# A change to a kernel

A Trainium2 kernel in raw Bass. Each change is traced through the code before it is run; then its result is given, and at the end why.

## The inputs

From the reference program:

~~~python
kernel_name = 'mk_dlrm_tower_d1_rec_r8_6635b7'
~~~

The reference program's inputs, by name, type and shape:

~~~text
r_dense_x: float32 [2048, 128]
ids: int32 [2048, 26]
tbl_0: float32 [125000, 128]
tbl_1: float32 [1000, 128]
tbl_2: float32 [12500, 128]
tbl_3: float32 [12500, 128]
tbl_4: float32 [12500, 128]
tbl_5: float32 [1000, 128]
tbl_6: float32 [12500, 128]
tbl_7: float32 [1250, 128]
tbl_8: float32 [1000, 128]
tbl_9: float32 [12500, 128]
tbl_10: float32 [1250, 128]
tbl_11: float32 [1250, 128]
tbl_12: float32 [1000, 128]
tbl_13: float32 [1000, 128]
tbl_14: float32 [1000, 128]
tbl_15: float32 [1250, 128]
tbl_16: float32 [12500, 128]
tbl_17: float32 [12500, 128]
tbl_18: float32 [12500, 128]
tbl_19: float32 [1250, 128]
tbl_20: float32 [1250, 128]
tbl_21: float32 [1000, 128]
tbl_22: float32 [1250, 128]
tbl_23: float32 [1250, 128]
tbl_24: float32 [1000, 128]
tbl_25: float32 [1000, 128]
W_top1: float32 [479, 512]
b_top1: float32 [512]
W_top2: float32 [512, 256]
b_top2: float32 [256]
W_top3: float32 [256, 1]
~~~

## The kernel

This version passes the check below.

~~~python
from contextlib import ExitStack
import numpy as np
import concourse.bass as bass
from concourse import mybir
P = 128
B = 2048
D = 128
NF = 27
DENSE = 26
QUAD = 32
SPG = P // QUAD
GROUPS = P // SPG
TILES = B // P
BT = 4
NB = TILES // BT
SB = BT * P
ONEHOT = [1, 5, 8, 12, 13, 14, 21, 24, 25]
GATHERED = [f for f in range(26) if f not in ONEHOT]
NG = len(GATHERED)
NO = len(ONEHOT)
OH_ROWS = 1000
OH_K = 8
OH_P = OH_ROWS // OH_K
OH_SPLIT = 112
TCH = 4
TF = (NG + TCH - 1) // TCH
GC = 4
CG = GROUPS // GC
GS = 2
IDB = 3
IR, IW = 3, 172
NS = 4
NX = 1
NA = NO - NX
ND = 1 + NO - NS
COLUMN_OF = GATHERED + ONEHOT[NA:] + ONEHOT[NO - NS:NA] + [DENSE] + ONEHOT[:NO - NS]
NPAIR = NF * (NF - 1) // 2
HALF = (NF - 1) // 2
TOP = NF - HALF
PITCH = NF + HALF
ZK = 3
ZP = NPAIR // ZK
H1, H2 = 512, 256
M1, M2 = H1 // P, H2 // P
F32 = mybir.dt.float32
F32R = mybir.dt.float32r
I32 = mybir.dt.int32
ALU = mybir.AluOpType
ACT = mybir.ActivationFunctionType
JOBS = [(b, 0, SB) for b in range(NB - 1)] + [(NB - 1, 0, 2 * P), (NB - 1, 2 * P, 3 * P)]
TAIL_JOB = (NB - 1, SB - P, SB)
def pair_order():
    return [(g, (g + k) % NF) for g in range(NF) for k in range(1, HALF + 1)]
def top1_row_order():
    first = {}
    for i in range(NF):
        for j in range(i + 1, NF):
            first[(i, j)] = len(first)
    rows = []
    for a, b in pair_order():
        i, j = sorted((COLUMN_OF[a], COLUMN_OF[b]))
        rows.append(first[(i, j)])
    return rows + list(range(NPAIR, NPAIR + D))
def tile_steps(t):
    b, u = divmod(t, BT)
    last = b == NB - 1
    T = [("T", t, c) for c in range(TF)]
    G = [("G", t, c) for c in range(GC)]
    Z = [("Z", t - 1)]
    PL = [("P", t + 1)] if t + 1 < TILES else []
    O = [("O", b + 1, m) for m in range(NO)]
    def L(job):
        return [("L", job, 1, m) for m in range(M1)] + [("L", job, 2, m) for m in range(M2)] + [("L", job, 3, 0)]
    def halves(m, h):
        return [("H", b + 1, m, h)]
    J = L(b - 1) if b else []
    N, E = L(NB - 1), L(NB)
    if t == 0:
        A = [("O", 0, m) for m in range(NA)]
        S = [("S", m) for m in range(NA)]
        return (S[0:4] + A[0:1] + S[4:5] + A[1:2] + S[5:6] + T[0:1] + A[2:3] + S[6:7] + T[1:2] + A[3:4] + S[7:8]
                + T[2:3] + A[4:5] + T[3:4] + A[5:6] + T[4:5] + A[6:8] + [("P", 0)] + O[0:1] + G[0:1] + PL + G[1:2] + O[1:2] + G[2:4])
    if t == TILES - 1:
        return T[0:1] + N[4:5] + T[1:2] + N[5:6] + T[2:3] + Z + T[3:4] + N[6:7] + E[0:3] + T[4:5] + E[3:4] + G + E[4:5]
    if last and u == 0:
        return T[0:4] + Z + T[4:5] + J[0:2] + G[0:1] + PL + G[1:2] + J[2:3] + G[2:4]
    if last and u == 1:
        return T[0:2] + J[3:4] + T[2:3] + Z + T[3:5] + J[4:5] + G[0:1] + PL + G[1:2] + J[5:6] + G[2:4]
    if last:
        return T[0:2] + J[6:7] + T[2:3] + Z + T[3:5] + N[0:2] + G[0:1] + PL + G[1:2] + N[2:4] + G[2:4]
    if u == 0:
        return T[0:2] + O[0:1] + T[2:3] + Z + T[3:4] + J[0:1] + T[4:5] + O[1:2] + G[0:1] + PL + G[1:2] + J[1:2] + G[2:4]
    if u == 1 and b == 0:
        return T[0:2] + O[2:3] + T[2:3] + Z + T[3:5] + halves(3, 0) + G[0:1] + PL + G[1:2] + halves(3, 1) + G[2:4]
    if u == 1:
        return T[0:2] + J[2:3] + T[2:3] + O[2:3] + T[3:5] + J[3:4] + Z + G[0:1] + PL + G[1:2] + O[3:4] + G[2:4]
    if u == 2 and b == 0:
        return T[0:4] + Z + O[4:5] + T[4:5] + halves(5, 0) + G[0:1] + PL + G[1:2] + halves(5, 1) + G[2:4]
    if u == 2:
        return T[0:2] + J[4:5] + T[2:4] + Z + T[4:5] + O[4:5] + G[0:1] + PL + G[1:2] + O[5:6] + G[2:4]
    if b == 0:
        return T[0:3] + O[6:7] + T[3:4] + Z + O[7:8] + T[4:5] + halves(8, 0) + G[0:2] + halves(8, 1) + G[2:3] + PL + G[3:4]
    return T[0:2] + J[5:6] + T[2:3] + O[6:7] + T[3:4] + Z + T[4:5] + O[7:8] + J[6:7] + G[0:2] + O[8:9] + G[2:3] + PL + G[3:4]
def beside(step):
    return step[0] == "L" and step[1] >= NB - 2 and step[3] % 2 == 1
END = [("Z", TILES - 1), ("L", NB, 2, 1), ("L", NB, 3, 0)]
TAIL = [("L", 1, m) for m in range(M1)] + [("L", 2, m) for m in range(M2)] + [("L", 3, 0)]
def bank_uses():
    steps = [s for t in range(TILES) for s in tile_steps(t) if s[0] in "ZL"] + END
    return [s for s in steps if not beside(s)], [s for s in steps if beside(s)]
BACK_INDEX, PROD_INDEX = [{s: i for i, s in enumerate(uses)} for uses in bank_uses()]
def onehots_of(t):
    return [s[:3] for s in tile_steps(t) if (s[0] == "O" and s[1] > 0) or (s[0] == "H" and s[3] == 0)]
def ahead_of(t):
    return (2, 1, 2, 1) if t == 0 else (0, 6, 0, 0) if t + 1 < TILES and onehots_of(t + 1) else (0, 0, 0, 0)
def order_of(b, m):
    return NO * b + m - NX * (b > 0)
NP = NO * NB - NX
def build(nc, dense_t, ids, ids_t, w1, b1, w2, b2, w3, out, tables):
    with ExitStack() as ctx:
        def sb(name, shape, dt=F32):
            return ctx.enter_context(nc.sbuf_tensor(name, shape, dt))
        def psum(name, shape):
            return ctx.enter_context(nc.psum_tensor(name, shape, F32))
        def sem(name):
            return ctx.enter_context(nc.semaphore(name))
        ct = sb("ct", [P, 2, GROUPS, SPG, QUAD])
        gat = sb("gat", [P, GS, NG, D])
        idx = sb("idx", [P, TILES, NG + NX], I32)
        idb = sb("idb", [P, IDB, IR, IW + 1], I32)
        tab_hi = sb("tab_hi", [P, NO, OH_K, D], F32R)
        tab_lo = sb("tab_lo", [P, NO, OH_K, D], F32R)
        ring = sb("ring", [P, OH_K, IR * IW], F32R)
        oh = sb("oh", [P, 2, ND, SB])
        oh_last = sb("oh_last", [P, NS, SB])
        rowid_i = sb("rowid_i", [P, OH_K], I32)
        rowid = sb("rowid", [P, OH_K])
        ident = sb("ident", [P, P])
        z1_flat = sb("z1", [P, GROUPS * NF])
        z1 = z1_flat[:, :].rearrange("p (g f) -> p g f", f=NF)
        zc = z1_flat[:, 0:NPAIR]
        z2 = sb("z2", [P, NF, PITCH])
        zt = sb("zt", [P, ZK, SB])
        w1z = sb("w1z", [P, ZK, H1])
        w1d = sb("w1d", [P, H1])
        w2s = sb("w2s", [P, M1, H2])
        w3s = sb("w3s", [P, M2])
        b1s = sb("b1s", [P, M1])
        b2s = sb("b2s", [P, M2])
        h1 = sb("h1", [P, M1, SB])
        h2 = sb("h2", [P, M2, SB])
        front = psum("front", [P, 2, TCH, P])
        prod = psum("prod", [P, SB])
        gram = psum("gram", [P, 4, SB])
        back = psum("back", [P, SB])
        tail_banks = [front[:, i, :, :].rearrange("p f s -> p (f s)") for i in range(2)]
        tail_banks += [gram[:, i, :] for i in range(4)]
        tail_banks += [front[:, 0, 1:TCH, :].rearrange("p f s -> p (f s)")]
        ids_in = sem("ids_in")
        id_rows_in = sem("id_rows_in")
        rows_ready = sem("rows_ready")
        spread = sem("spread")
        spread_copied = sem("spread_copied")
        ids_rest_in = sem("ids_rest_in")
        dense_in = [sem(f"dense_in{i}") for i in range(2)]
        gathered = [[sem(f"gathered{i}_{c}") for c in range(TF)] for i in range(GS)]
        idb_in = [sem(f"idb_in{i}") for i in range(IDB)]
        table_in = [sem(f"table_in{m}") for m in range(NO)]
        weights_in = sem("weights_in")
        rowid_made = sem("rowid_made")
        ident_zeroed = sem("ident_zeroed")
        ident_ready = sem("ident_ready")
        rowid_ready = sem("rowid_ready")
        pads_ready = sem("pads_ready")
        hi_ready = sem("hi_ready")
        halves_copied = sem("halves_copied")
        lo_ready = sem("lo_ready")
        transposed = sem("transposed")
        front_free = sem("front_free")
        built = sem("built")
        used = sem("used")
        prod_free = sem("prod_free")
        placed = sem("placed")
        gram_done = sem("gram_done")
        gram_act = sem("gram_act")
        gram_dve = sem("gram_dve")
        z1_turned = sem("z1_turned")
        z2_wrapped = sem("z2_wrapped")
        pairs_ready = sem("pairs_ready")
        back_done = sem("back_done")
        back_free = sem("back_free")
        beside_done = sem("beside_done")
        tail_done = sem("tail_done")
        tail_free = sem("tail_free")
        y_ready = sem("y_ready")
        y_out = sem("y_out")
        def fill_columns(t, c):
            part = (c + TF - 1) % TF if t < BT else c
            return range(part * TCH, min((part + 1) * TCH, NG))
        def extra(t, c):
            return NX if t < BT and c == 0 else 0
        def extra_rows(t, e):
            return oh_last[:, e, t * D:(t + 1) * D]
        def gathers_landed(t, c):
            return sum(len(fill_columns(i, c)) + extra(i, c) for i in range(t % GS, t + 1, GS))
        def raw_table(m):
            if m < 2:
                return gat[0:OH_P, GS - 1, m * OH_K:(m + 1) * OH_K, :].rearrange("p i d -> p (i d)")
            if m < 5:
                return oh[0:OH_P, 1, 2 * (m - 2):2 * (m - 1), :].rearrange("p e s -> p (e s)")
            if m < 6:
                return oh_last[0:OH_P, NX:NX + 2, :].rearrange("p e s -> p (e s)")
            if m < 8:
                return h1[0:OH_P, 2 * (m - 6):2 * (m - 5), :].rearrange("p m s -> p (m s)")
            return zt[0:OH_P, 0:2, :].rearrange("p k s -> p (k s)")
        id_rows = idb[0:NA, 0, :, :].rearrange("p r c -> p (r c)")[:, 0:SB]
        id_rows_f = tab_lo[0:NA, NO - 1, 0:BT, :].rearrange("p k s -> p (k s)")
        pick_row = tab_hi[0:NA, NO - 1, 0:NA, :]
        ids_homes = [h2[:, 0, :], h2[:, 1, :], zt[:, 2, :]]
        def spread_ids(m):
            return gram[:, m % 2, :]
        def table_half(h):
            return gram[0:OH_P, 2 + h, :]
        def gram_bank(n):
            return gram[:, n % 4, 0:CG * NF].rearrange("p (i f) -> p i f", f=NF)
        def products_home(b, m):
            return oh[:, b % 2, 1 + m, :] if m < NO - NS else oh_last[:, (m + NX - (NO - NS)) % NS, :]
        yrow = h1[0:1, 0, :]
        block = ctx.enter_context(nc.Block())
        @block.sync
        def _(sp):
            def load_idb(n):
                b, m = divmod(n + NX, NO)
                if n >= NA + IDB:
                    sp.wait_ge(built, OH_K * (n - IDB + 1))
                src = ids_t[m:m + 1, b * IR * IW:(b + 1) * IR * IW].rearrange("a (r c) -> a r c", r=IR)
                sp.dma_start(idb[:, n % IDB, :, 0:IW], src.to_broadcast([P, IR, IW])).then_inc(idb_in[n % IDB], 16)
            def load_dense(b):
                sp.dma_start(oh[:, b % 2, 0, :], dense_t[:, b * SB:(b + 1) * SB]).then_inc(dense_in[b % 2], 16)
            def store(job, columns):
                b, lo, hi = columns
                sp.wait_ge(y_ready, job + 1)
                sp.dma_start(out[b * SB + lo:b * SB + hi, :].rearrange("s a -> a s"), yrow[0:1, lo:hi]
                             ).then_inc(y_out, 16)
            sp.dma_start(idx[:, 0, :], ids[:, 0:NG + NX]).then_inc(ids_in, 16)
            sp.dma_start(id_rows, ids_t[0:NA, 0:SB]).then_inc(id_rows_in, 16)
            for m in range(NO):
                src = tables[ONEHOT[m]].rearrange("(p k) d -> p (k d)", k=OH_K)
                for lo, hi in ((0, OH_SPLIT), (OH_SPLIT, OH_P)):
                    sp.dma_start(raw_table(m)[lo:hi, :], src[lo:hi, :]).then_inc(table_in[m], 16)
                if m == 1:
                    sp.dma_start(idx[:, 1:TILES, :], ids[:, NG + NX:].rearrange("p (t f) -> p t f", f=NG + NX)
                                 ).then_inc(ids_rest_in, 16)
            sp.wait_ge(rows_ready, 2)
            for n in range(NA, NA + IDB):
                load_idb(n)
            load_dense(0)
            sp.dma_start(w1z[0:ZP, :, :], w1[0:NPAIR, :].rearrange("(k p) n -> p k n", p=ZP)).then_inc(weights_in, 16)
            sp.dma_start(w1d[:, :], w1[NPAIR:NPAIR + D, :]).then_inc(weights_in, 16)
            sp.dma_start(w2s[:, :, :], w2.rearrange("(k p) n -> p k n", p=P)).then_inc(weights_in, 16)
            with nc.allow_non_contiguous_dma(reason="small vectors, one element per partition"):
                sp.dma_start(w3s[:, :], w3.rearrange("(k p) n -> p (k n)", p=P)).then_inc(weights_in, 16)
                sp.dma_start(b1s[:, :], b1.rearrange("(k p) -> p k", p=P)).then_inc(weights_in, 16)
                sp.dma_start(b2s[:, :], b2.rearrange("(k p) -> p k", p=P)).then_inc(weights_in, 16)
            sp.wait_ge(lo_ready, NO)
            load_dense(1)
            for b in range(NB):
                for m in range(NO):
                    if order_of(b + 1, m) + IDB < NP:
                        load_idb(order_of(b + 1, m) + IDB)
                    if m == 2 and 2 <= b + 1 < NB:
                        sp.wait_ge(back_done, BACK_INDEX[("L", b - 1, 1, M1 - 1)] + 1)
                        sp.wait_ge(placed, BT * b)
                        load_dense(b + 1)
                if b > 0:
                    store(b - 1, JOBS[b - 1])
            for job in range(NB - 1, len(JOBS) - 1):
                store(job, JOBS[job])
            store(len(JOBS), (NB - 1, SB - 2 * P, SB))
            sp.wait_ge(y_out, 16 * len(JOBS))
        @block.gpsimd
        def _(pool):
            def gather(t):
                if t == GS - 1:
                    pool.wait_ge(lo_ready, 2)
                    pool.nop(nofuse=True)
                if t >= GS:
                    pool.wait_ge(transposed, TF * (t - GS + 1))
                    pool.nop(nofuse=True)
                for c in range(TF):
                    for i in fill_columns(t, c):
                        nc.gpsimd.indirect_dma_start(
                            out=gat[:, t % GS, i, :], out_offset=None, in_=tables[GATHERED[i]][:, :],
                            in_offset=bass.IndirectOffsetOnAxis(ap=idx[:, t, i:i + 1], axis=0),
                        ).then_inc(gathered[t % GS][c], 16)
                    for e, f in enumerate(ONEHOT[NA:NA + extra(t, c)]):
                        nc.gpsimd.indirect_dma_start(
                            out=extra_rows(t, e), out_offset=None, in_=tables[f][:, :],
                            in_offset=bass.IndirectOffsetOnAxis(ap=idx[:, t, NG + e:NG + e + 1], axis=0),
                        ).then_inc(gathered[t % GS][c], 16)
            nc.gpsimd.iota(rowid_i[:, :], pattern=[[1, OH_K]], base=0, channel_multiplier=OH_K).then_inc(rowid_made, 1)
            nc.gpsimd.memset(ident[:, :], 0.0).then_inc(ident_zeroed, 1)
            pool.wait_ge(ident_zeroed, 1)
            nc.gpsimd.affine_select(out=ident[:, :], in_=ident[:, :], compare_op=ALU.not_equal, fill=1.0, base=0,
                                    pattern=[[-1, P]], channel_multiplier=1).then_inc(ident_ready, 1)
            nc.gpsimd.memset(ct[:, :, :, :, NF:QUAD], 0.0).then_inc(pads_ready, 1)
            pool.wait_ge(ids_in, 16)
            pool.nop(nofuse=True)
            gather(0)
            pool.wait_ge(ids_rest_in, 16)
            pool.nop(nofuse=True)
            for t in range(1, TILES):
                gather(t)
        @block.tensor
        def _(pe):
            def transpose_fill(t, c):
                cols = fill_columns(t, c)
                pe.wait_ge(gathered[t % GS][c], 16 * gathers_landed(t, c))
                if TF * t + c >= 2:
                    pe.wait_ge(front_free, TF * t + c - 1)
                for n, col in enumerate(cols):
                    ins = nc.tensor.transpose(front[:, (TF * t + c) % 2, n, :], gat[:, t % GS, col, :], ident[:, :])
                for e in range(extra(t, c)):
                    ins = nc.tensor.transpose(front[:, (TF * t + c) % 2, len(cols) + e, :], extra_rows(t, e), ident[:, :])
                ins.then_inc(transposed, 1)
            def onehot_products(b, m, chunks=range(OH_K)):
                n = order_of(b, m)
                if n == 0:
                    pe.wait_ge(hi_ready, 1)
                    for k in range(OH_K):
                        pe.wait_ge(built, k + 1)
                        nc.tensor.matmul(prod[:, :], tab_hi[0:OH_P, m, k, :], ring[0:OH_P, k, 0:SB],
                                         start=(k == 0), stop=False)
                    pe.wait_ge(lo_ready, 1)
                    for k in range(OH_K):
                        nc.tensor.matmul(prod[:, :], tab_lo[0:OH_P, m, k, :], ring[0:OH_P, k, 0:SB],
                                         start=False, stop=(k == OH_K - 1)).then_inc(used, 1)
                    return
                if b == 0 or (b == 1 and m >= NA):
                    pe.wait_ge(hi_ready, m + 1)
                    pe.wait_ge(lo_ready, m + 1)
                if n > 0 and chunks[0] == 0:
                    pe.wait_ge(prod_free, n)
                for k in chunks:
                    pe.wait_ge(built, OH_K * n + k + 1)
                    nc.tensor.matmul(prod[:, :], tab_hi[0:OH_P, m, k, :], ring[0:OH_P, k, 0:SB],
                                     start=(k == 0), stop=False)
                    nc.tensor.matmul(prod[:, :], tab_lo[0:OH_P, m, k, :], ring[0:OH_P, k, 0:SB],
                                     start=False, stop=(k == OH_K - 1)).then_inc(used, 1)
            def spread_field(m):
                if m == 0:
                    pe.wait_ge(rows_ready, 2)
                if m >= 2:
                    pe.wait_ge(spread_copied, m - 1)
                nc.tensor.matmul(spread_ids(m), pick_row[:, m, :], id_rows_f, start=True, stop=True).then_inc(spread, 1)
            def gram_chunk(t, c):
                n = GC * t + c
                if n < 4:
                    pe.wait_ge(spread_copied, NA)
                    pe.wait_ge(lo_ready, NO)
                if c == 0:
                    pe.wait_ge(front_free, TF * (t + 1))
                    pe.wait_ge(placed, t + 1)
                    if t == 0:
                        pe.wait_ge(pads_ready, 1)
                if n >= 4:
                    pe.wait_ge(gram_dve if c % 2 else gram_act, GC // 2 * (t - 1) + c // 2 + 1)
                for i in range(CG):
                    for j in range(SPG):
                        one = ct[:, t % 2, c * CG + i, j, :]
                        ins = nc.tensor.matmul(gram_bank(n)[QUAD * j:QUAD * (j + 1), i, :], one, one[:, 0:NF],
                                               start=True, stop=True)
                ins.then_inc(gram_done, 1)
            def bank_clear(step):
                if step in PROD_INDEX:
                    pe.wait_ge(prod_free, NP + PROD_INDEX[step])
                elif BACK_INDEX[step] > 0:
                    pe.wait_ge(back_free, BACK_INDEX[step])
            def inputs_ready(job, n):
                if n == 1:
                    b, _, hi = JOBS[job]
                    pe.wait_ge(back_free, BACK_INDEX[("Z", BT * b + hi // P - 1)] + 1)
                    return
                for m in range((M1, M2)[n - 2]):
                    step = ("L", job, n - 1, m)
                    if step in PROD_INDEX:
                        pe.wait_ge(prod_free, NP + PROD_INDEX[step] + 1)
                    else:
                        pe.wait_ge(back_free, BACK_INDEX[step] + 1)
            def turn_pairs(t):
                pe.wait_ge(pairs_ready, t + 1)
                bank_clear(("Z", t))
                for k in range(ZK):
                    ins = nc.tensor.transpose(back[0:ZP, k * P:(k + 1) * P], zc[:, k * ZP:(k + 1) * ZP], ident[:, :])
                ins.then_inc(back_done, 1)
            def dense_part(bank, columns, m):
                b, lo, hi = columns
                nc.tensor.matmul(bank[:, 0:hi - lo], w1d[:, m * P:(m + 1) * P], oh[:, b % 2, 0, lo:hi], start=True, stop=False)
            def layer_block(bank, columns, n, m):
                b, lo, hi = columns
                units = slice(m * P, (m + 1) * P)
                dst = bank[:, 0:hi - lo]
                if n == 1:
                    if columns != TAIL_JOB:
                        dense_part(bank, columns, m)
                    for k in range(ZK):
                        ins = nc.tensor.matmul(dst, w1z[0:ZP, k, units], zt[0:ZP, k, lo:hi],
                                               start=False, stop=(k == ZK - 1))
                elif n == 2:
                    for k in range(M1):
                        ins = nc.tensor.matmul(dst, w2s[:, k, units], h1[:, k, lo:hi], start=(k == 0), stop=(k == M1 - 1))
                else:
                    for k in range(M2):
                        for j in range((hi - lo) // P):
                            ins = nc.tensor.matmul(bank[QUAD * j:QUAD * j + 1, 0:P], w3s[:, k:k + 1],
                                                   h2[:, k, lo + j * P:lo + (j + 1) * P],
                                                   start=(k == 0), stop=(k == M2 - 1))
                return ins
            def layer_step(job, n, m):
                if (job, n, m) == (0, 1, 0):
                    pe.wait_ge(weights_in, 16 * 6)
                bank_clear(("L", job, n, m))
                if m == 0:
                    inputs_ready(job, n)
                if beside(("L", job, n, m)):
                    layer_block(prod, JOBS[job], n, m).then_inc(beside_done, 1)
                else:
                    layer_block(back, JOBS[job], n, m).then_inc(back_done, 1)
            pe.wait_ge(ident_ready, 1)
            for t in range(TILES):
                for kind, *q in tile_steps(t):
                    if kind == "T":
                        transpose_fill(*q)
                    elif kind == "S":
                        spread_field(*q)
                    elif kind == "O":
                        onehot_products(*q)
                    elif kind == "H":
                        b, m, h = q
                        onehot_products(b, m, range(h * OH_K // 2, (h + 1) * OH_K // 2))
                    elif kind == "G":
                        gram_chunk(*q)
                    elif kind == "Z":
                        turn_pairs(*q)
                    elif kind == "L":
                        layer_step(*q)
            for m in range(M1):
                if m == 2:
                    pe.wait_ge(gram_act, GC // 2 * (TILES - 1) + 1)
                    pe.wait_ge(gram_dve, GC // 2 * (TILES - 1) + 1)
                dense_part(tail_banks[m], TAIL_JOB, m)
            turn_pairs(TILES - 1)
            layer_step(*END[1][1:])
            pe.wait_ge(back_free, BACK_INDEX[("Z", TILES - 1)] + 1)
            for m in range(M1):
                layer_block(tail_banks[m], TAIL_JOB, 1, m).then_inc(tail_done, 1)
            layer_step(*END[2][1:])
            _, lo, hi = TAIL_JOB
            for k in range(M1):
                pe.wait_ge(tail_free, k + 1)
                for m in range(M2):
                    ins = nc.tensor.matmul(tail_banks[M1 + m][:, 0:P], w2s[:, k, m * P:(m + 1) * P], h1[:, k, lo:hi],
                                           start=(k == 0), stop=(k == M1 - 1))
                    if k == M1 - 1:
                        ins.then_inc(tail_done, 1)
            for k in range(M2):
                pe.wait_ge(tail_free, M1 + k + 1)
                ins = nc.tensor.matmul(tail_banks[M1 + M2][0:1, 0:P], w3s[:, k:k + 1], h2[:, k, lo:hi],
                                       start=(k == 0), stop=(k == M2 - 1))
            ins.then_inc(tail_done, 1)
        @block.scalar
        def _(act):
            def split_high(m):
                act.wait_ge(table_in[m], 32)
                nc.scalar.copy(tab_hi[0:OH_P, m, :, :].rearrange("p k d -> p (k d)"), raw_table(m)).then_inc(hi_ready, 1)
            def copy_halves(m):
                act.wait_ge(table_in[m], 32)
                if m > 0:
                    act.wait_ge(lo_ready, m)
                for h in range(2):
                    nc.scalar.copy(table_half(h), raw_table(m)[:, h * SB:(h + 1) * SB]).then_inc(halves_copied, 1)
            def copy_products(b, m):
                n = order_of(b, m)
                act.wait_ge(used, OH_K * (n + 1))
                if (b, m) == (1, 0):
                    act.wait_ge(lo_ready, 5)
                if b > 0 and m == NO - NS:
                    act.wait_ge(placed, BT * b)
                nc.scalar.copy(products_home(b, m), prod[:, :]).then_inc(prod_free, 1)
            def place_columns(t):
                b, u = divmod(t, BT)
                if u == 0:
                    act.wait_ge(prod_free, order_of(b + 1, 0))
                    act.wait_ge(dense_in[b % 2], 16 * (b // 2 + 1))
                if t >= 2:
                    act.wait_ge(gram_done, GC * (t - 1))
                src = oh[:, b % 2, :, u * P:(u + 1) * P].rearrange("p e (j g) -> p e j g", j=SPG)
                nc.scalar.copy(ct[:, t % 2, :, :, NG + NS:NF].rearrange("p g j e -> p e j g"), src)
                first = NX if b == 0 else 0
                src = oh_last[:, first:NS, u * P:(u + 1) * P].rearrange("p e (j g) -> p e j g", j=SPG)
                nc.scalar.copy(ct[:, t % 2, :, :, NG + first:NG + NS].rearrange("p g j e -> p e j g"), src
                               ).then_inc(placed, 1)
            def copy_fill(t, c):
                act.wait_ge(transposed, TF * t + c + 1)
                cols = fill_columns(t, c)
                n = len(cols) + extra(t, c)
                src = front[:, (TF * t + c) % 2, 0:n, :].rearrange("p f (j g) -> p f j g", j=SPG)
                nc.scalar.copy(ct[:, t % 2, :, :, cols.start:cols.start + n].rearrange("p g j f -> p f j g"), src
                               ).then_inc(front_free, 1)
            def copy_gram(t, c):
                act.wait_ge(gram_done, GC * t + c + 1)
                if c == 0 and t > 0:
                    act.wait_ge(z1_turned, t)
                nc.scalar.copy(z1[:, c * CG:(c + 1) * CG, :], gram_bank(GC * t + c)).then_inc(gram_act, 1)
            def copy_pairs(t):
                u = t % BT
                if t == 0:
                    act.wait_ge(lo_ready, NO)
                act.wait_ge(back_done, BACK_INDEX[("Z", t)] + 1)
                nc.scalar.copy(zt[0:ZP, :, u * P:(u + 1) * P], back[0:ZP, 0:ZK * P].rearrange("p (k s) -> p k s", k=ZK)
                               ).then_inc(back_free, 1)
            def finish_block(bank, columns, job, n, m, free):
                _, lo, hi = columns
                if n < 3:
                    h, bias = ((h1, b1s), (h2, b2s))[n - 1]
                    if (n, m) == (1, 0) and 0 < job < NB:
                        act.wait_ge(y_out, 16 * job)
                    nc.scalar.activation(h[:, m, lo:hi], bank[:, 0:hi - lo], ACT.Relu, bias=bias[:, m:m + 1]
                                         ).then_inc(free, 1)
                else:
                    for j in range((hi - lo) // P):
                        ins = nc.scalar.copy(yrow[0:1, lo + j * P:lo + (j + 1) * P], bank[QUAD * j:QUAD * j + 1, 0:P])
                    ins.then_inc(y_ready, 1)
                    if free is not tail_free:
                        act.wait_ge(y_ready, job + 1)
                        act.nop(nofuse=True).then_inc(free, 1)
            def finish_step(job, n, m):
                if (job, n, m) == (0, 1, 0):
                    act.wait_ge(weights_in, 16 * 6)
                if beside(("L", job, n, m)):
                    act.wait_ge(beside_done, PROD_INDEX[("L", job, n, m)] + 1)
                    finish_block(prod, JOBS[job], job, n, m, prod_free)
                else:
                    act.wait_ge(back_done, BACK_INDEX[("L", job, n, m)] + 1)
                    finish_block(back, JOBS[job], job, n, m, back_free)
            def copy_spread(m):
                act.wait_ge(spread, m + 1)
                if m >= 3:
                    act.wait_ge(built, OH_K * (m - 2))
                nc.scalar.copy(ids_homes[m % 3], spread_ids(m)).then_inc(spread_copied, 1)
            for m in range(3):
                copy_spread(m)
            split_high(0)
            copy_halves(0)
            split_high(1)
            for t in range(TILES):
                for kind, *q in tile_steps(t):
                    if kind == "T":
                        copy_fill(*q)
                    elif kind == "O":
                        if q[0] == 0:
                            copy_halves(q[1] + 1)
                            if q[1] + 2 < NO:
                                split_high(q[1] + 2)
                        copy_products(*q)
                        if q[0] == 0 and q[1] + 3 < NA:
                            copy_spread(q[1] + 3)
                        if tuple(q) == (0, NA - 1):
                            for m in range(NA + 1, NO):
                                copy_halves(m)
                    elif kind == "H" and q[2] == 1:
                        copy_products(*q[:2])
                    elif kind == "P":
                        place_columns(*q)
                    elif kind == "G" and q[1] % 2 == 0:
                        copy_gram(*q)
                    elif kind == "Z":
                        copy_pairs(*q)
                    elif kind == "L":
                        finish_step(*q)
            copy_pairs(TILES - 1)
            finish_step(*END[1][1:])
            for i, (_, n, m) in enumerate(TAIL):
                if i == M1:
                    finish_step(*END[2][1:])
                act.wait_ge(tail_done, i + 1)
                finish_block(tail_banks[i], TAIL_JOB, len(JOBS), n, m, tail_free)
        @block.vector
        def _(dve):
            def split_low(m):
                dve.wait_ge(hi_ready, m + 1)
                for h in range(2):
                    dve.wait_ge(halves_copied, 2 * m + h + 1)
                    rows = slice(h * OH_K // 2, (h + 1) * OH_K // 2)
                    ins = nc.vector.tensor_sub(tab_lo[0:OH_P, m, rows, :].rearrange("p k d -> p (k d)"), table_half(h),
                                               tab_hi[0:OH_P, m, rows, :].rearrange("p k d -> p (k d)"))
                ins.then_inc(lo_ready, 1)
            def build_chunk(b, m, k):
                n = order_of(b, m)
                if b == 0:
                    if k == 0:
                        dve.wait_ge(spread_copied, m + 1)
                    if n > 0:
                        dve.wait_ge(used, OH_K * (n - 1) + k + 1)
                    nc.vector.tensor_scalar(ring[0:OH_P, k, 0:SB], ids_homes[m % 3][0:OH_P, :], rowid[0:OH_P, k:k + 1], None,
                                            ALU.is_equal).then_inc(built, 1)
                    return
                if k == 0:
                    dve.wait_ge(idb_in[n % IDB], 16 * ((n - NA) // IDB + 1))
                dve.wait_ge(used, OH_K * (n - 1) + k + 1)
                nc.vector.tensor_scalar(ring[0:OH_P, k, :], idb[0:OH_P, n % IDB, :, 0:IW], rowid[0:OH_P, k:k + 1], None,
                                        ALU.is_equal).then_inc(built, 1)
            def copy_gram(t, c):
                dve.wait_ge(gram_done, GC * t + c + 1)
                if c == 1 and t > 0:
                    dve.wait_ge(z1_turned, t)
                nc.vector.tensor_copy(z1[:, c * CG:(c + 1) * CG, :], gram_bank(GC * t + c)).then_inc(gram_dve, 1)
            def pick_pairs(t):
                dve.wait_ge(gram_act, GC // 2 * (t + 1))
                dve.wait_ge(gram_dve, GC // 2 * (t + 1))
                if t > 0:
                    dve.wait_ge(pairs_ready, t)
                nc.vector.transpose(z2[:, :, 0:QUAD], z1[:, :, :].rearrange("p g f -> p f g")).then_inc(z1_turned, 1)
                dve.wait_ge(z1_turned, t + 1)
                nc.vector.tensor_copy(z2[:, TOP:NF, NF:PITCH], z2[:, TOP:NF, 0:HALF]).then_inc(z2_wrapped, 1)
                if t > 0:
                    dve.wait_ge(back_done, BACK_INDEX[("Z", t - 1)] + 1)
                nc.vector.tensor_copy(zc[:, 0:TOP * HALF].rearrange("p (g k) -> p g k", k=HALF), windows(z2, 0, TOP))
                dve.wait_ge(z2_wrapped, t + 1)
                nc.vector.tensor_copy(zc[:, TOP * HALF:NPAIR].rearrange("p (g k) -> p g k", k=HALF),
                                      windows(z2, TOP, HALF)).then_inc(pairs_ready, 1)
            dve.wait_ge(rowid_made, 1)
            nc.vector.tensor_copy(rowid[:, :], rowid_i[:, :]).then_inc(rowid_ready, 1)
            dve.wait_ge(rowid_ready, 1)
            dve.wait_ge(ident_ready, 1)
            nc.vector.tensor_copy(pick_row, ident[0:NA, 0:NA].unsqueeze(2).to_broadcast([NA, NA, P])).then_inc(rows_ready, 1)
            dve.wait_ge(id_rows_in, 16)
            nc.vector.tensor_copy(id_rows_f, id_rows).then_inc(rows_ready, 1)
            def build(field, lo, hi):
                _, b, m = field
                for k in range(lo, hi):
                    build_chunk(b, m, k)
            build(("O", 0, 0), 0, OH_K)
            split_low(0)
            for m in range(1, NA):
                split_low(m)
                build(("O", 0, m), 0, OH_K)
            for m in range(NA, NO):
                split_low(m)
            made = 0
            for t in range(TILES):
                fields = onehots_of(t)
                if t > 0 and not (t % BT == 0 and fields):
                    pick_pairs(t - 1)
                if fields:
                    build(fields[0], made, OH_K)
                if t > 0 and t % BT == 0 and fields:
                    pick_pairs(t - 1)
                for field in fields[1:]:
                    build(field, 0, OH_K)
                made = 0
                for c in range(GC):
                    if c % 2:
                        copy_gram(t, c)
                    if ahead_of(t)[c]:
                        build(onehots_of(t + 1)[0], made, made + ahead_of(t)[c])
                    made += ahead_of(t)[c]
            pick_pairs(TILES - 1)
def windows(z2, row, n):
    flat = z2[:, :, :].rearrange("p g f -> p (g f)")
    start = row * PITCH + row + 1
    rows = flat[:, start:start + (n - 1) * (PITCH + 1) + HALF]
    return bass.AP(tensor=rows.tensor, offset=rows.offset, ap=[list(rows.ap[0]), [PITCH + 1, n], [1, HALF]])
def kernel(**inputs):
    import concourse.bacc as bacc
    from concourse.bass_utils import run_bass_kernel_spmd as run
    nc = bacc.Bacc("TRN2", target_bir_lowering=False, num_devices=1, dynamic_dma_scratch_size=8192)
    laid = {
        "dense_t": np.asarray(inputs["r_dense_x"]).T,
        "ids": np.asarray(inputs["ids"])[:, GATHERED + ONEHOT[NA:]].reshape(TILES, P, NG + NX).transpose(1, 0, 2).reshape(P, -1),
        "ids_t": np.pad(np.asarray(inputs["ids"]).T[ONEHOT].reshape(NO, NB, SB), ((0, 0), (0, 0), (0, IR * IW - SB))
                        ).reshape(NO, NB * IR * IW),
        "w1": np.asarray(inputs["W_top1"])[top1_row_order()],
        "b1": inputs["b_top1"],
        "w2": inputs["W_top2"],
        "b2": inputs["b_top2"],
        "w3": inputs["W_top3"],
    }
    for f in range(26):
        laid[f"tbl_{f}"] = inputs[f"tbl_{f}"]
    arrays, aps = {}, {}
    for name, a in laid.items():
        a = np.ascontiguousarray(a)
        arrays["in_" + name] = a
        aps[name] = nc.dram_tensor("in_" + name, a.shape, mybir.dt.from_np(a.dtype), kind="ExternalInput").ap()
    out = nc.dram_tensor("out_y", (B, 1), F32, kind="ExternalOutput").ap()
    tables = [aps.pop(f"tbl_{f}") for f in range(26)]
    build(nc, out=out, tables=tables, **aps)
    r = run(nc, [arrays], core_ids=[0])
    return r.results[0]["out_y"]
~~~

## The check

Each version is built for the chip and then run in the instruction-level simulator with its race detector on. The run must end, and the outputs must be finite and agree with the reference within bounds. A version can fail by a data race, a semaphore race, a deadlock, NaN or inf, wrong values, a read of memory that it has not written, or a refusal by the build. The simulator fills memory that was never written with NaN and refuses most reads of bytes that still belong to an earlier tile.

## Change 1, to the kernel above

~~~diff
--- before.py
+++ after.py
@@ -30,7 +30,7 @@
 IDB = 3
 IR, IW = 3, 172
 NS = 4
-NX = 1
+NX = 0
 NA = NO - NX
 ND = 1 + NO - NS
 COLUMN_OF = GATHERED + ONEHOT[NA:] + ONEHOT[NO - NS:NA] + [DENSE] + ONEHOT[:NO - NS]
@@ -79,21 +79,22 @@
         A = [("O", 0, m) for m in range(NA)]
         S = [("S", m) for m in range(NA)]
         return (S[0:4] + A[0:1] + S[4:5] + A[1:2] + S[5:6] + T[0:1] + A[2:3] + S[6:7] + T[1:2] + A[3:4] + S[7:8]
-                + T[2:3] + A[4:5] + T[3:4] + A[5:6] + T[4:5] + A[6:8] + [("P", 0)] + O[0:1] + G[0:1] + PL + G[1:2] + O[1:2] + G[2:4])
+                + T[2:3] + A[4:5] + S[8:9] + T[3:4] + A[5:6] + T[4:5] + A[6:9] + [("P", 0)]
+                + O[0:1] + G[0:1] + PL + G[1:2] + O[1:2] + G[2:4])
     if t == TILES - 1:
-        return T[0:1] + N[4:5] + T[1:2] + N[5:6] + T[2:3] + Z + T[3:4] + N[6:7] + E[0:3] + T[4:5] + E[3:4] + G + E[4:5]
+        return T[0:2] + Z + E[0:2] + T[2:3] + E[2:5] + T[3:5] + E[5:6] + G
     if last and u == 0:
-        return T[0:4] + Z + T[4:5] + J[0:2] + G[0:1] + PL + G[1:2] + J[2:3] + G[2:4]
+        return T[0:4] + Z + T[4:5] + J[0:1] + G[0:1] + PL + G[1:2] + J[1:2] + G[2:4] + J[2:4]
     if last and u == 1:
-        return T[0:2] + J[3:4] + T[2:3] + Z + T[3:5] + J[4:5] + G[0:1] + PL + G[1:2] + J[5:6] + G[2:4]
+        return T[0:2] + Z + T[2:3] + J[4:5] + T[3:5] + G[0:1] + PL + G[1:2] + J[5:6] + G[2:4] + J[6:7]
     if last:
-        return T[0:2] + J[6:7] + T[2:3] + Z + T[3:5] + N[0:2] + G[0:1] + PL + G[1:2] + N[2:4] + G[2:4]
+        return T[0:2] + Z + N[0:2] + T[2:3] + N[2:4] + T[3:5] + N[4:5] + G[0:1] + PL + G[1:2] + N[5:6] + G[2:4] + N[6:7]
     if u == 0:
-        return T[0:2] + O[0:1] + T[2:3] + Z + T[3:4] + J[0:1] + T[4:5] + O[1:2] + G[0:1] + PL + G[1:2] + J[1:2] + G[2:4]
+        return T[0:2] + O[0:1] + T[2:3] + Z + T[3:5] + O[1:2] + J[0:1] + G[0:1] + PL + G[1:2] + J[1:2] + G[2:4]
     if u == 1 and b == 0:
         return T[0:2] + O[2:3] + T[2:3] + Z + T[3:5] + halves(3, 0) + G[0:1] + PL + G[1:2] + halves(3, 1) + G[2:4]
     if u == 1:
-        return T[0:2] + J[2:3] + T[2:3] + O[2:3] + T[3:5] + J[3:4] + Z + G[0:1] + PL + G[1:2] + O[3:4] + G[2:4]
+        return T[0:2] + J[2:3] + T[2:3] + O[2:3] + T[3:5] + J[3:4] + G[0:1] + PL + G[1:2] + O[3:4] + Z + G[2:4]
     if u == 2 and b == 0:
         return T[0:4] + Z + O[4:5] + T[4:5] + halves(5, 0) + G[0:1] + PL + G[1:2] + halves(5, 1) + G[2:4]
     if u == 2:
@@ -103,7 +104,7 @@
     return T[0:2] + J[5:6] + T[2:3] + O[6:7] + T[3:4] + Z + T[4:5] + O[7:8] + J[6:7] + G[0:2] + O[8:9] + G[2:3] + PL + G[3:4]
 def beside(step):
     return step[0] == "L" and step[1] >= NB - 2 and step[3] % 2 == 1
-END = [("Z", TILES - 1), ("L", NB, 2, 1), ("L", NB, 3, 0)]
+END = [("Z", TILES - 1), ("L", NB, 3, 0)]
 TAIL = [("L", 1, m) for m in range(M1)] + [("L", 2, m) for m in range(M2)] + [("L", 3, 0)]
 def bank_uses():
     steps = [s for t in range(TILES) for s in tile_steps(t) if s[0] in "ZL"] + END
@@ -215,7 +216,7 @@
             return zt[0:OH_P, 0:2, :].rearrange("p k s -> p (k s)")
         id_rows = idb[0:NA, 0, :, :].rearrange("p r c -> p (r c)")[:, 0:SB]
         id_rows_f = tab_lo[0:NA, NO - 1, 0:BT, :].rearrange("p k s -> p (k s)")
-        pick_row = tab_hi[0:NA, NO - 1, 0:NA, :]
+        pick_row = tab_hi[0:NA, NO - 2:NO, :, :].rearrange("p m k d -> p (m k) d")[:, 2 * OH_K - NA:2 * OH_K, :]
         ids_homes = [h2[:, 0, :], h2[:, 1, :], zt[:, 2, :]]
         def spread_ids(m):
             return gram[:, m % 2, :]
@@ -270,6 +271,7 @@
                         load_idb(order_of(b + 1, m) + IDB)
                     if m == 2 and 2 <= b + 1 < NB:
                         sp.wait_ge(back_done, BACK_INDEX[("L", b - 1, 1, M1 - 1)] + 1)
+                        sp.wait_ge(gram_done, GC * (BT * b + 2))
                         sp.wait_ge(placed, BT * b)
                         load_dense(b + 1)
                 if b > 0:
@@ -450,11 +452,10 @@
                     pe.wait_ge(gram_dve, GC // 2 * (TILES - 1) + 1)
                 dense_part(tail_banks[m], TAIL_JOB, m)
             turn_pairs(TILES - 1)
-            layer_step(*END[1][1:])
             pe.wait_ge(back_free, BACK_INDEX[("Z", TILES - 1)] + 1)
             for m in range(M1):
                 layer_block(tail_banks[m], TAIL_JOB, 1, m).then_inc(tail_done, 1)
-            layer_step(*END[2][1:])
+            layer_step(*END[1][1:])
             _, lo, hi = TAIL_JOB
             for k in range(M1):
                 pe.wait_ge(tail_free, k + 1)
@@ -559,7 +560,8 @@
                         copy_fill(*q)
                     elif kind == "O":
                         if q[0] == 0:
-                            copy_halves(q[1] + 1)
+                            if q[1] + 1 < NO:
+                                copy_halves(q[1] + 1)
                             if q[1] + 2 < NO:
                                 split_high(q[1] + 2)
                         copy_products(*q)
@@ -579,10 +581,9 @@
                     elif kind == "L":
                         finish_step(*q)
             copy_pairs(TILES - 1)
-            finish_step(*END[1][1:])
             for i, (_, n, m) in enumerate(TAIL):
                 if i == M1:
-                    finish_step(*END[2][1:])
+                    finish_step(*END[1][1:])
                 act.wait_ge(tail_done, i + 1)
                 finish_block(tail_banks[i], TAIL_JOB, len(JOBS), n, m, tail_free)
         @block.vector
~~~

### Trace

Step 1, inventory of the hunks.
- `NX = 0` gives NA = 9, ND = 6, NP = 36; it touches `idx`, `oh_last`, `products_home`, `raw_table(5)`, `idb` slots and `COLUMN_OF`.
- `tile_steps`: t = 0 gains S[8] and A[8]; the lists for t = 15, last u = 0, 1, 2, and u = 0 are reordered. For u = 1, b > 0, `Z` moves behind `G[1:2] + O[3:4]`.
- `END` loses ("L", 4, 2, 1); the PE and ACT epilogues follow.
- `pick_row` moves to nine rows over tables 7 and 8 of `tab_hi`.
- SP gains `sp.wait_ge(gram_done, GC * (BT * b + 2))`.
- ACT guards `copy_halves` with `q[1] + 1 < NO`.

Step 2, shapes under NX = 0. `COLUMN_OF` is 17 gathered, 4 of `ONEHOT[5:9]`, dense, then 5. `products_home` sends m = 5..8 to `oh_last` 0..3, which `place_columns` puts in columns 17..20; `oh[:, b % 2]` has 6 rows for columns 21..26. These agree. `fill_columns(t, 0)` for t < 4 is column 16 alone and `extra` is 0, so n = 1. `raw_table(5)` is `oh_last[0:2]`; its first overwrite, `copy_products(0, 5)`, follows both ACT reads of it on the same engine and waits `used` 48, behind `lo_ready` 6. No fault here.

Step 3, `pick_row`. It is 16 joined rows, [7:16]: table 7's k = 7 and all of table 8, on 9 partitions. Does `split_high(7)` overwrite it before S[8] reads it? ACT runs `split_high(7)` in O(0,5), ahead of `copy_spread(8)`. But ACT has first run `copy_fill(0, 3)`, which waits `transposed` 4, and PE's list is A[4], S[8], T[3]. The Trainium skill's TensorE page says matmuls complete in program order, so S[8] is done. The same chain precedes `split_low(8)` over `id_rows_f`, through `hi_ready` 9.

Step 4, field 8 in block 0. S[8] writes gram bank 0 after `spread_copied` 7, which means copy 6 has left that bank. `copy_spread(8)` writes `zt[:, 2, :]` after `built` 48, when field 5 has finished with it. `raw_table(8)` uses `zt` rows 0 and 1 only. `copy_halves(8)` runs in O(0,7) and waits `lo_ready` 8; `split_low(8)` then lets O(0,8) go. Could `copy_pairs(0)` overwrite `zt[:, 2]` under build (0,8)? ACT's own `copy_products(0, 8)` waits `used` 72, which PE gives only after `built` 72. Closed.

Step 5, `idb`. n = 9, 10, 11 go to slots 0, 1, 2 after `rows_ready` 2, so `id_rows` in slot 0 has been read. n = 12 waits `built` 80, the end of field 9. `(n - NA) // IDB + 1` counts 1 for n = 9 and 2 for n = 12.

Step 6, the SP wait. For b = 1 it is `gram_done` 24, the end of tile 5; for b = 2 it is 40. Before blocking at b = 1, SP has issued n = 21, 22, 23, covering (2,3), (2,4), (2,5); tile 5 builds (2,3) and part of (2,4). `place_columns(8)` is in tile 7. It does not deadlock.

Step 7, the reordered lists except u = 1. At t = 12, J[0:4] ends before Z(12) at t = 13, so `zt[:, :, 0:128]` is free when rewritten. At t = 14, Z(13) precedes N[0], whose input wait is Z(13). At t = 15, Z(14) precedes E[0], and E[5] is L(4,2,1) in `prod`, so `END` rightly keeps only L(4,3,0). Bank indices are computed from the same lists. `y_out` still totals 80. In each of these lists, Z stands before `G[0:1]`.

Step 8, u = 1 with b = 1, t = 5:
`T[0:2] + J[2:3] + T[2:3] + O[2:3] + T[3:5] + J[3:4] + G[0:1] + PL + G[1:2] + O[3:4] + Z + G[2:4]`.
Z is `turn_pairs(4)`, reading `zc`. And `zc = z1_flat[:, 0:NPAIR]` is elements 0..350 of `z1`. Which writers share them? `copy_gram(5, 0)` on ACT writes `z1[:, 0:8, :]`, flat 0..215. `copy_gram(5, 1)` on VectorE writes flat 216..431. Both cover the pairs of tile 4.

Step 9, what orders those writes behind the read? ACT's copy waits `gram_done` 21 and `act.wait_ge(z1_turned, t)`, that is 5. The fifth `z1_turned` comes from the transpose of `z1` into `z2`, before `pick_pairs(4)` writes `zc`. So it frees the old gram data but does not protect the pairs. The protection used to come from PE order: with Z(4) ahead of G(5,0), `gram_done` 21 implied that the transposes of `zc` had completed. Now G(5,0) is issued before Z(4). `gram_chunk(5, 0)` waits `front_free` 30, `placed` 6 and `gram_act` 9, none of which implies `pairs_ready` 5 or the completion of Z(4).

Step 10, could another wait on ACT supply it? In tile 5 ACT passes T copies, finish J[2], O(2,2), finish J[3], then `copy_gram(5, 0)`; its `copy_pairs(4)` comes later in the list. O(2,2) does bear on part of it. VectorE runs `pick_pairs(4)` before building (2,2), so `copy_products(2, 2)` follows, in issue order, the `zc` writes by VectorE. PE's read still lies later: Z(4) comes after G(5,1) and O(2,3). No semaphore held by ACT then counts that read.

Step 11, the VectorE half. `copy_gram(5, 1)` waits `gram_done` 22, and its c = 1 wait is `z1_turned` 5 again. G(5,1) is also ahead of Z(4) on PE, so flat 216..350 is rewritten without order against the transposes. In practice both copies are released before PE reaches Z: O(2,3) alone puts 16 matmuls in between. Z(4) would then turn gram values of tile 5 into `zt`, giving wrong pairs for tile 4. Tile 9 (b = 2) repeats it.

Step 12, weighing. Tiles 0 to 4 look ordered, and no wait cycle or illegal operand was found. The first fault met is in tile 5: ACT's write of `z1` flat 0..215 against PE's read of `zc`, ordered by nothing on every schedule. Wrong finite values would follow, but the race detector should report the unordered accesses first. The forecast is a data race.

Verdict before the run: it fails with a data race (chance of passing: 3 in 100).

### Result

The version failed with a data race.

~~~text
RaceCondition: Single-core race (core 0)
READ(z1) without proper synchronization with prior op WRITE(z1) which is Activation instruction #118, but this READ is only synchronized with Activation instructions through #117.
Prior Instruction I-5110 : ACT TensorCopy wait:S[z1_turned]>=5 out=[dt.float32@z1_set:[[864, 128], [1, 216]]] in=[dt.float32@gram_set:[[2048, 128], [1, 216]]]  update:S[gram_act]++1
Current Instruction I-2545 :  PE Matmult wait:S[back_free]>=8 out=[dt.float32@back_set:[[512, 117], [1, 128]]] in=[dt.float32@ident_set:[[128, 128], [1, 128]], dt.float32@z1_set:[[864, 128], [1, 117]]] start_tensor_calc=True stop_tensor_calc=True is_transpose=True tile_size=(128, 128) tile_position=(0, 0) 
~~~

## Trying a fix

Steps 8 to 10 found this. I-2545 is PE's Z(4), reading `zc` in `z1`; I-5110 is ACT's `copy_gram(5, 0)`, whose `z1_turned` 5 orders no write behind that read. Z must again precede G(5,0) and G(5,1), also in tile 9. Only that list position is undone.

~~~diff
--- before.py
+++ after.py
@@ -95,5 +95,5 @@
         return T[0:2] + O[2:3] + T[2:3] + Z + T[3:5] + halves(3, 0) + G[0:1] + PL + G[1:2] + halves(3, 1) + G[2:4]
     if u == 1:
-        return T[0:2] + J[2:3] + T[2:3] + O[2:3] + T[3:5] + J[3:4] + G[0:1] + PL + G[1:2] + O[3:4] + Z + G[2:4]
+        return T[0:2] + J[2:3] + T[2:3] + O[2:3] + T[3:5] + J[3:4] + Z + G[0:1] + PL + G[1:2] + O[3:4] + G[2:4]
     if u == 2 and b == 0:
         return T[0:4] + Z + O[4:5] + T[4:5] + halves(5, 0) + G[0:1] + PL + G[1:2] + halves(5, 1) + G[2:4]
~~~

With Z(4) ahead of G(5,0), `gram_done` 21 and 22 imply that PE has read `zc`, so both writers of `z1` follow it; tile 9 is alike. VectorE picks the pairs before it finishes (2,2), so PE does not block. Bank indices are recomputed from the lists. The SP wait for 24 chunks stays reachable with the fields already loaded. What remains is a fault hidden in the reordered last tiles or the ninth spread field; recounting found none. Chance of passing: 93 in 100.

The patched version passed the check.

The run confirms that Z ahead of G in the u = 1 list removes the reported race, and no other fault showed; the patched version was not run on a chip. The patch cures the fault. It takes back the whole u = 1 hunk, so turning the pairs behind `G[1:2] + O[3:4]` is given up, while the rest of the change stays. The one list serves tiles 5 and 9. The added SP wait on `gram_done` was not tested alone.

## Why change 1 failed

The rule is the code's: `zc` shares bytes with `z1`, and list order protected it. With Z before G, matmuls completing in program order made `gram_done` imply the read for both copies. ACT had a second guard: `copy_pairs(4)` waited `back_done` for Z(4) ahead of `copy_gram(5, 0)`. A chip would be harmed too, because its engines synchronize only through semaphores: tile 4's pairs could be replaced by tile 5's gram values. That wrong output was not run.

The trace in hindsight. Steps 8 to 10 decided it: the shared bytes, G(5,0) issued ahead of Z(4), and no ACT wait that counts PE's read.

Step 10 is false in "VectorE runs `pick_pairs(4)` before building (2,2)": `ahead_of(4)` is (0, 6, 0, 0), so chunks 0 to 5 are built in tile 4 and only 6 and 7 come after it. The full `used` wait still makes its conclusion hold.

Step 9's "none of which implies `pairs_ready` 5" overlooks `front_free` 30: `copy_fill(5, 4)` follows `copy_products(2, 2)` on ACT, which needs chunk 7, issued behind `pick_pairs(4)`. The missing order is PE's read alone.

The result settles the ACT half. The VectorE half of step 11 and the repeat in tile 9 were not reported; the patched version has neither.

To carry over. When a step is moved in an engine's issue order, list the buffers it reads or writes and check whether a later step's completion semaphore was standing in for that access; here `gram_done` protected `zc`, which shares bytes with `z1`, only while Z was issued before G.
